# A change to a kernel

A Trainium2 kernel in Tile for eight cores. Each change is traced through the code before it is run; then its result is given, and at the end why.

## The inputs

From the reference program:

~~~python
kernel_name = 'mk_decoder_preln_d1_seqx_r4_38d478'
~~~

The reference program's inputs, by name, type and shape, before any split over the cores:

~~~text
x: bfloat16 [4, 512, 512]
ctx_1024: bfloat16 [4, 512, 256]
L0_attn_W_DKV_w: bfloat16 [128, 512]
L0_attn_W_DKV_b: bfloat16 [128]
L0_attn_W_UK_w: bfloat16 [2048, 128]
L0_attn_W_UK_b: bfloat16 [2048]
L0_attn_W_UV_w: bfloat16 [2048, 128]
L0_attn_W_UV_b: bfloat16 [2048]
L0_attn_W_KR_w: bfloat16 [64, 128]
L0_attn_W_KR_b: bfloat16 [64]
L0_attn_W_DQ_w: bfloat16 [384, 512]
L0_attn_W_DQ_b: bfloat16 [384]
L0_attn_W_UQ_w: bfloat16 [2048, 384]
L0_attn_W_UQ_b: bfloat16 [2048]
L0_attn_W_QR_w: bfloat16 [64, 128]
L0_attn_W_QR_b: bfloat16 [64]
L0_attn_W_O_w: bfloat16 [512, 2048]
L0_attn_W_O_b: bfloat16 [512]
L0_xattn_Wq: bfloat16 [128, 256]
L0_xattn_bq: bfloat16 [128]
L0_xattn_Wk: bfloat16 [128, 256]
L0_xattn_bk: bfloat16 [128]
L0_ffn_router_w: bfloat16 [8, 512]
L0_ffn_wg: bfloat16 [8, 512, 352]
L0_ffn_wu: bfloat16 [8, 512, 352]
L0_ffn_wd: bfloat16 [8, 352, 512]
L0_ffn_sg: bfloat16 [512, 704]
L0_ffn_su: bfloat16 [512, 704]
L0_ffn_sd: bfloat16 [704, 512]
~~~

## The kernel

This version passes the check below.

~~~python
import concourse.bass as bass
import concourse.tile as tile
from concourse import mybir
F32 = mybir.dt.float32
BF = mybir.dt.bfloat16
F16 = mybir.dt.float16
F32R = mybir.dt.float32r
ALU = mybir.AluOpType
ACT = mybir.ActivationFunctionType
AX = mybir.AxisListType
ALL8 = ("core_a", "core_b", "hbm")
BATCH = ("core_a", "core_b")
NH = 16
E, H = 8, 352
HS = 704
def input_shard_spec():
    return {
        "x": (BATCH, None, None),
        "ctx_1024": (BATCH, None, None),
        "L0_attn_W_UV_w": (ALL8, None),
        "L0_attn_W_UV_b": (ALL8,),
        "L0_attn_W_O_w": (None, ALL8),
    }
def kernel(tc, ins, outs):
    nc = tc.nc
    out = outs[0]
    I = {k.replace("L0_attn_", "").replace("L0_xattn_", "x").replace("L0_ffn_", "f"): v for k, v in ins.items()}
    from contextlib import ExitStack
    with ExitStack() as es:
        es.enter_context(nc.allow_non_contiguous_dma(reason="small bias columns"))
        sb = es.enter_context(tc.sbuf_pool(name="sb", bufs=1))
        wk = es.enter_context(tc.sbuf_pool(name="wk", bufs=2))
        ps = es.enter_context(tc.psum_pool(name="ps", bufs=2))
        off_pe = nc.tensor.snap((nc.tensor.partition_id() % 2) * 256)
        half_pl = nc.gpsimd.snap(nc.gpsimd.partition_id() % 2)
        wuq = sb.tile([128, NH, 384], BF, name="wuq", tag="wq")
        wuk = sb.tile([128, NH, 128], BF, name="wuk", tag="wuk")
        wuv = sb.tile([128, 2, 128], BF, name="wuv")
        wo = sb.tile([128, 4, 256], BF, name="wo")
        bq = sb.tile([128, NH], BF, name="bq")
        bv = sb.tile([128, 2], BF, name="bv")
        xraw = sb.tile([128, 4, 512], BF, name="xraw", tag="r4a")
        ctx = sb.tile([128, 4, 256], BF, name="ctx", tag="ctx")
        wdkv = sb.tile([128, 512], BF, name="wdkv")
        wdq = sb.tile([128, 3, 512], BF, name="wdq", tag="wdq")
        xbb = sb.tile([128, 2], BF, name="xbb")
        bo = sb.tile([128, 512], BF, name="bo")
        xwq = sb.tile([128, 256], BF, name="xwq")
        xwk = sb.tile([128, 256], BF, name="xwk")
        rw = sb.tile([8, 512], BF, name="rw")
        def pcol(v):
            return v[:].rearrange("(c p) -> p c", p=128)
        UQ = I["W_UQ_w"][:, :].rearrange("(h p) c -> p h c", p=128)
        UK = I["W_UK_w"][:, :].rearrange("(h p) c -> p h c", p=128)
        X = I["x"][0, :, :].rearrange("(t p) d -> p t d", p=128)
        bcol = sb.tile([128, 8], F32, name="bcol")
        nc.sync.dma_start(out=xraw[:, 0:2], in_=X[:, 0:2])
        nc.sync.dma_start(out=xraw[:, 2:4], in_=X[:, 2:4])
        nc.gpsimd.dma_start(out=bcol[:, 0:1], in_=pcol(I["W_DKV_b"]))
        nc.gpsimd.dma_start(out=bcol[:, 1:4], in_=pcol(I["W_DQ_b"]))
        nc.sync.dma_start(out=wdkv[:], in_=I["W_DKV_w"][:, :])
        nc.sync.dma_start(out=wdq[:], in_=I["W_DQ_w"][:, :].rearrange("(c p) d -> p c d", p=128))
        nc.sync.dma_start(out=wuk[:, 0:4], in_=UK[:, 0:4])
        nc.scalar.dma_start(out=bq[:], in_=pcol(I["W_UQ_b"]))
        nc.sync.dma_start(out=wuq[:, 0:4], in_=UQ[:, 0:4])
        nc.scalar.dma_start(out=bv[:], in_=pcol(I["W_UV_b"]))
        nc.sync.dma_start(out=wuk[:, 4:16], in_=UK[:, 4:16])
        nc.sync.dma_start(out=wo[:], in_=I["W_O_w"][:, :].rearrange("(c p) d -> p c d", p=128))
        nc.sync.dma_start(out=wuv[:], in_=I["W_UV_w"][:, :].rearrange("(h p) c -> p h c", p=128))
        nc.sync.dma_start(out=wuq[:, 4:8], in_=UQ[:, 4:8])
        nc.sync.dma_start(out=wuq[:, 8:12], in_=UQ[:, 8:12])
        nc.sync.dma_start(out=wuq[:, 12:16], in_=UQ[:, 12:16])
        nc.sync.dma_start(out=bo[:], in_=I["W_O_b"][:].partition_broadcast(128))
        nc.sync.dma_start(out=ctx[:], in_=I["ctx_1024"][0, :, :].rearrange("(t p) d -> p t d", p=128))
        nc.sync.dma_start(out=xwq[:], in_=I["xWq"][:, :])
        nc.sync.dma_start(out=xwk[:], in_=I["xWk"][:, :])
        nc.sync.dma_start(out=xbb[:, 0:1], in_=pcol(I["xbq"]))
        nc.sync.dma_start(out=xbb[:, 1:2], in_=pcol(I["xbk"]))
        nc.sync.dma_start(out=rw[:], in_=I["frouter_w"][:, :])
        sg = sb.tile([128, 4, HS], BF, name="sg")
        su = sb.tile([128, 4, HS], BF, name="su")
        sd = sb.tile([128, 6, 512], BF, name="sd")
        nc.sync.dma_start(out=sg[:], in_=I["fsg"][:, :].rearrange("(c p) h -> p c h", p=128))
        nc.sync.dma_start(out=su[:], in_=I["fsu"][:, :].rearrange("(c p) h -> p c h", p=128))
        nc.sync.dma_start(out=sd[:, 0:5, :], in_=I["fsd"][0:640, :].rearrange("(c p) d -> p c d", p=128))
        nc.sync.dma_start(out=sd[0:64, 5, :], in_=I["fsd"][640:704, :])
        EW = 2 * 4 * H + 3 * 512
        we = {}
        def load_expert(e, tag):
            w = sb.tile([128, EW], BF, name=f"we{e}", tag=tag)
            nc.sync.dma_start(out=w[:, 0:4 * H].rearrange("p (c h) -> p c h", c=4), in_=I["fwg"][e].rearrange("(c p) h -> p c h", p=128))
            nc.sync.dma_start(out=w[:, 4 * H:8 * H].rearrange("p (c h) -> p c h", c=4), in_=I["fwu"][e].rearrange("(c p) h -> p c h", p=128))
            nc.sync.dma_start(out=w[:, 8 * H:8 * H + 1024].rearrange("p (c d) -> p c d", c=2), in_=I["fwd"][e, 0:256, :].rearrange("(c p) d -> p c d", p=128))
            nc.sync.dma_start(out=w[0:96, 8 * H + 1024:], in_=I["fwd"][e, 256:352, :])
            we[e] = w
        for e in range(E - 1):
            load_expert(e, f"we{e}")
        idf = sb.tile([128, 128], F32, name="idf")
        nc.gpsimd.memset(idf[:], 0.0)
        nc.gpsimd.affine_select(out=idf[:], in_=idf[:], compare_op=ALU.not_equal, fill=1.0, base=0,
                                pattern=[[-1, 128]], channel_multiplier=1)
        idb = sb.tile([128, 128], BF, name="idb")
        idh = sb.tile([128, 128], F16, name="idh")
        ones = sb.tile([128, 128], F16, name="ones")
        nc.gpsimd.memset(ones[:], 1.0)
        nhalf = sb.tile([128, 4], F32, name="nhalf")
        nc.gpsimd.memset(nhalf[:], -0.5)
        def p_s():
            return ps.tile([128, 2, 512], F32, name="p_s", tag="s", bufs=2)
        def p_a():
            return ps.tile([128, 512], F32, name="p_a", tag="a", bufs=3)
        def p_ab():
            return ps.tile([128, 1024], BF, name="p_ab", tag="a", bufs=3)
        def p_t(dt):
            return ps.tile([128, 1024], dt, name="p_t", tag="t", bufs=1)
        mm = nc.tensor.matmul
        G8 = [list(range(8))]
        def ln_stats(srcs, name):
            nt = len(srcs)
            mv = sb.tile([128, nt, 2], F32, name=name + "_mv")
            ve = sb.tile([128, nt], F32, name=name + "_ve")
            rs = sb.tile([128, nt], F32, name=name + "_rs")
            for _ in ln_steps(srcs, mv, ve, rs):
                pass
            return mv, rs
        def ln_steps(srcs, mv, ve, rs):
            nt = len(srcs)
            for t, src in enumerate(srcs):
                st = wk.tile([128, 6], F32, name="bnst", bufs=4)
                nc.vector.bn_stats(out=st[:], in_=src)
                yield
                nc.vector.bn_aggr(out=mv[:, t, :], in_=st[:])
                yield
            nc.vector.tensor_scalar_add(ve[:], mv[:, :, 1], 1e-5)
            yield
            nc.gpsimd.tensor_tensor(out=rs[:], in0=ve[:], in1=nhalf[:, 0:nt], op=ALU.pow)
            yield
        def ln_begin(src, name):
            mv = sb.tile([128, 1, 2], F32, name=name + "_mv")
            ve = sb.tile([128, 1], F32, name=name + "_ve")
            rs = sb.tile([128, 1], F32, name=name + "_rs")
            return mv, rs, ln_steps([src], mv, ve, rs)
        ET = mybir.EngineType
        tiles = {}
        wdkvT = sb.tile([128, 4, 128], F32R, name="wdkvT", tag="wdkvT")
        wdqT = sb.tile([128, 4, 384], F32R, name="wdqT", tag="wdqT")
        xT = sb.tile([128, 4, 512], F32R, name="xT", tag="xT")
        cqT = sb.tile([128, 3, 256], F32R, name="cqT")
        ckvT = sb.tile([128, 512], F32R, name="ckvT")
        ckv = sb.tile([128, 4, 128], F16, name="ckv")
        qbs = sb.tile([128, NH], F32, name="qbs")
        scale = 1.0 / (128.0 ** 0.5)
        def st_wdkvT():
            pt = p_t(BF)
            for c in range(4):
                nc.tensor.transpose(pt[:, c * 128:(c + 1) * 128], wdkv[:, c * 128:(c + 1) * 128], idb[:])
            nc.scalar.copy(wdkvT[:].rearrange("p c k -> p (c k)"), pt[:, 0:512])
        def st_wdqT(g):
            pt = ps.tile([128, 2048], BF, name="p_w", tag="s", bufs=2)
            for k in range(2):
                for j in range(3):
                    c = g * 2 + k
                    nc.tensor.transpose(pt[:, (k * 3 + j) * 128:(k * 3 + j + 1) * 128], wdq[:, j, c * 128:(c + 1) * 128], idb[:])
            nc.scalar.copy(wdqT[:, g * 2:g * 2 + 2, :].rearrange("p c k -> p (c k)"), pt[:, 0:768])
        def st_xn(t, mv, rs, k):
            xn = sb.tile([128, 512], F32, name=f"l1_n{t}", tag=f"xn{t}")
            nc.vector.tensor_scalar(out=xn[:], in0=xraw[:, t, :], scalar1=mv[:, k, 0:1], scalar2=rs[:, k:k + 1],
                                    op0=ALU.subtract, op1=ALU.mult)
            return xn
        def st_xT(t, xn):
            p = p_a()
            for c in range(4):
                nc.tensor.transpose(p[:, c * 128:(c + 1) * 128], xn[:, c * 128:(c + 1) * 128], idf[:])
            dst, srcp = xT[:, :, t * 128:(t + 1) * 128], p[:].rearrange("p (c q) -> p c q", c=4)
            if t % 2 == 0:
                nc.vector.tensor_copy(dst, srcp)
            else:
                nc.scalar.copy(dst, srcp)
        def st_cq(j):
            p = p_a()
            for c in range(4):
                mm(p[:, 0:256], lhsT=wdqT[:, c, j * 128:(j + 1) * 128], rhs=xT[:, c, bass.ds(off_pe, 256)], start=(c == 0), stop=(c == 3))
            nc.scalar.activation(cqT[:, j, :], p[:, 0:256], ACT.Identity, bias=bcol[:, 1 + j:2 + j])
        def st_ckv():
            p = p_s()[:, 0, :]
            for c in range(4):
                mm(p, lhsT=wdkvT[:, c, :], rhs=xT[:, c, :], start=(c == 0), stop=(c == 3))
            nc.vector.tensor_scalar_add(ckvT[:], p, bcol[:, 0:1])
        def st_ckvn():
            p = p_a()
            for t in range(4):
                nc.tensor.transpose(p[:, t * 128:(t + 1) * 128], ckvT[:, t * 128:(t + 1) * 128].bitcast(F32), idf[:])
            nc.scalar.copy(ckv[:].rearrange("p t k -> p (t k)"), p[:])
        def st_qb(h0, h1):
            p = p_a()
            for h in range(h0, h1):
                mm(p[:, h:h + 1], lhsT=wuk[:, h, :], rhs=bq[:, h:h + 1], start=True, stop=True)
            nc.vector.tensor_scalar_mul(qbs[:, h0:h1], p[:, h0:h1], scale)
        def st_a(h):
            p = p_a()
            for c in range(3):
                mm(p[:, c * 128:(c + 1) * 128], lhsT=wuq[:, h, c * 128:(c + 1) * 128], rhs=wuk[:, h, :], start=True, stop=True)
            tiles["pA", h] = p
        def st_aev(h):
            p = tiles.pop(("pA", h))
            A = wk.tile([128, 384], F32R, name="A", bufs=4)
            if h % 2 == 0:
                nc.vector.tensor_copy(A[:], p[:, 0:384])
            else:
                nc.scalar.copy(A[:], p[:, 0:384])
            tiles["A", h] = A
        ctxT = sb.tile([128, 2, 512], BF, name="ctxT", tag="ctxT")
        xwT = sb.tile([128, 4, 128], BF, name="xwT")
        xqk = sb.tile([128, 2, 512], F32R, name="xqk")
        attT = sb.tile([128, 4, 512], F16, name="attT")
        def st_ctxT():
            nc.vector.tensor_copy(bcol[:, 4:6], xbb[:])
            pt = p_ab()
            for c in range(2):
                for t in range(4):
                    nc.tensor.transpose(pt[:, c * 512 + t * 128:c * 512 + (t + 1) * 128], ctx[:, t, c * 128:(c + 1) * 128], idb[:])
            nc.vector.tensor_copy(ctxT[:].rearrange("p c t -> p (c t)"), pt[:])
            pt = p_ab()
            for i, w in enumerate((xwq, xwk)):
                for c in range(2):
                    nc.tensor.transpose(pt[:, (i * 2 + c) * 128:(i * 2 + c + 1) * 128], w[:, c * 128:(c + 1) * 128], idb[:])
            nc.scalar.copy(xwT[:].rearrange("p c t -> p (c t)"), pt[:, 0:512])
        def st_xqk(i):
            p = p_a()
            for c in range(2):
                mm(p[:], lhsT=xwT[:, i * 2 + c, :], rhs=ctxT[:, c, :], start=(c == 0), stop=(c == 1))
            nc.scalar.activation(xqk[:, i, :], p[:], ACT.Identity, bias=bcol[:, 4 + i:5 + i])
        def st_xs(g):
            p = p_s()
            for k in range(2):
                m = g * 2 + k
                mm(p[:, k, :], lhsT=xqk[:, 0, m * 128:(m + 1) * 128], rhs=xqk[:, 1, :], start=True, stop=True)
            tiles["xs", g] = p
        def st_xt(g):
            P, _ = tiles.pop(("P", 100 + g))
            pt = p_t(F16)
            for n in range(4):
                for k in range(2):
                    nc.tensor.transpose(pt[:, n * 256 + k * 128:n * 256 + (k + 1) * 128], P[:, k, n * 128:(n + 1) * 128], idh[:])
            tiles["T", 100 + g] = pt
        def st_xev(g):
            pt = tiles.pop(("T", 100 + g))
            nc.vector.tensor_copy(attT[:, :, g * 256:(g + 1) * 256], pt[:].rearrange("p (n q) -> p n q", n=4))
        payB = sb.tile([128, 2 * 512 + 8], F16, name="payB")
        allB = sb.tile([128, 8, 2 * 512 + 8], F16, name="allB", tag="allB")
        woT = sb.tile([128, 2, 512], BF, name="woT", tag="ctx2")
        def st_woT():
            pt = p_t(BF)
            for h in range(2):
                for c in range(4):
                    nc.tensor.transpose(pt[:, h * 512 + c * 128:h * 512 + (c + 1) * 128], wo[:, c, h * 128:(h + 1) * 128], idb[:])
            nc.vector.tensor_copy(woT[:].rearrange("p h o -> p (h o)"), pt[:])
        def st_B(h):
            p = p_a()
            mm(p[:], lhsT=wuv[:, h, :], rhs=woT[:, h, :], start=True, stop=True)
            if h == 0:
                nc.scalar.copy(payB[:, h * 512:(h + 1) * 512], p[:])
            else:
                nc.vector.tensor_copy(payB[:, h * 512:(h + 1) * 512], p[:])
        def st_Bb():
            p = p_a()
            for c in range(4):
                for h in range(2):
                    mm(p[:, c:c + 1], lhsT=woT[:, h, c * 128:(c + 1) * 128], rhs=bv[:, h:h + 1], start=(h == 0), stop=(h == 1))
            nc.vector.tensor_copy(payB[:, 1024:1028], p[:, 0:4])
            nc.vector.tensor_tensor(out=payB[:, 1028:1032], in0=p[:, 0:4], in1=payB[:, 1024:1028], op=ALU.subtract)
        def st_Bsend():
            with tc.collective(replica_groups=G8, shared_outs=[allB[:]], sems=1) as cc:
                (sB,) = cc.sems
                cc.remote_dma_broadcast_einops(allB[:], payB[:], remote_sem=sB, repeat="R p f -> S p R f")
                cc.wait_inc(sB, 16, acquire=[allB[:]])
        obh = sb.tile([128, 2, 4], F16, name="obh")
        def st_obh():
            obs = sb.tile([128, 4], F32, name="obs")
            obp = sb.tile([128, 8, 4], F32, name="obp")
            nc.vector.tensor_tensor(out=obp[:], in0=allB[:, :, 1024:1028], in1=allB[:, :, 1028:1032], op=ALU.add)
            nc.vector.tensor_reduce(out=obs[:], in_=obp[:].rearrange("p r c -> p c r"), axis=AX.X, op=ALU.add)
            nc.vector.tensor_copy(obh[:, 0, :], obs[:])
            nc.vector.tensor_sub(obh[:, 1, :], obs[:], obh[:, 0, :])
        xbs = []
        def st_xb(t):
            xb = sb.tile([128, 512], F32, name=f"xb{t}", tag=f"xn{2 + t}")
            nc.gpsimd.tensor_tensor(out=xb[:], in0=xraw[:, bass.ds(half_pl * 2 + t, 1), :].rearrange("p a d -> p (a d)"), in1=bo[:], op=ALU.add)
            xbs.append(xb)
        UT = sb.tile([128, NH, 256], F16, name="UT", tag="xT")
        def st_q(h):
            p = p_a()
            A = tiles.pop(("A", h))
            for c in range(3):
                mm(p[:, 0:256], lhsT=A[:, c * 128:(c + 1) * 128], rhs=cqT[:, c, :], start=(c == 0), stop=(c == 2))
            qT = wk.tile([128, 256], F32R, name="qT", bufs=4)
            nc.scalar.activation(qT[:], p[:, 0:256], ACT.Identity, bias=qbs[:, h:h + 1], scale=scale)
            tiles["q", h] = qT
        def st_s(h):
            p = p_s()
            qT = tiles.pop(("q", h))
            for t in range(2):
                mm(p[:, t, :], lhsT=qT[:, t * 128:(t + 1) * 128], rhs=ckvT[:], start=True, stop=True)
            tiles["xs", h - 100] = p
        def st_soft(h):
            p = tiles.pop(("xs", h - 100))
            nmx = wk.tile([128, 2], F32, name="nmx", bufs=4)
            nc.vector.tensor_reduce(out=nmx[:], in_=p[:], axis=AX.X, op=ALU.max, negate=True)
            P = wk.tile([128, 2, 512], F16, name="P", bufs=5)
            den = wk.tile([128, 2], F32, name="den", bufs=4)
            for t in range(2):
                nc.scalar.activation(P[:, t, :], p[:, t, :], ACT.Exp, bias=nmx[:, t:t + 1], accum_out=den[:, t:t + 1])
            tiles["P", h] = (P, den)
        def st_norm(h):
            P, den = tiles["P", h]
            rden = wk.tile([128, 2], F32, name="rden", bufs=4)
            nc.vector.reciprocal(rden[:], den[:])
            for t in range(2):
                nc.gpsimd.tensor_scalar(out=P[:, t, :], in0=P[:, t, :], scalar1=rden[:, t:t + 1], scalar2=1.0, op0=ALU.mult, op1=ALU.mult)
        def st_t(h):
            P, _ = tiles.pop(("P", h))
            pt = p_t(F16)
            for n in range(4):
                for t in range(2):
                    nc.tensor.transpose(pt[:, n * 256 + t * 128:n * 256 + (t + 1) * 128], P[:, t, n * 128:(n + 1) * 128], idh[:])
            tiles["T", h] = pt
        def st_ev(h):
            PT = wk.tile([128, 4, 256], F16, name="PT", bufs=3)
            nc.vector.tensor_copy(PT[:].rearrange("p n q -> p (n q)"), tiles.pop(("T", h))[:])
            tiles["PT", h] = PT
        def st_u(h):
            PT = tiles.pop(("PT", h))
            p = p_a()
            for n in range(4):
                mm(p[:, 0:256], lhsT=ckv[:, n, :], rhs=PT[:, n, :], start=(n == 0), stop=(n == 3))
            tiles["U", h] = p
        def st_uev(h):
            nc.scalar.copy(UT[:, h, :], tiles.pop(("U", h))[:, 0:256])
        rwT = sb.tile([128, 4, 8], BF, name="rwT")
        def st_rwT():
            pt = p_ab()
            for c in range(4):
                nc.tensor.transpose(pt[:, c * 8:(c + 1) * 8], rw[:, c * 128:(c + 1) * 128], idb[0:8, 0:8])
            nc.scalar.copy(rwT[:].rearrange("p c e -> p (c e)"), pt[:, 0:32])
        x1 = sb.tile([128, 2, 512], F32, name="x1", tag="wdqT")
        x2 = sb.tile([128, 2, 512], F32, name="x2", tag="wuk")
        x1T = sb.tile([128, 4, 256], F16, name="x1T", tag="wdq")
        x2T = sb.tile([128, 4, 256], F16, name="x2T", tag="wdkvT")
        x2n = [None, None]
        pO = {}
        def st_o(t, h0, h1):
            if h0 == 0:
                pO[t] = p_s()
            for h in range(h0, h1):
                r, hl = h // 2, h % 2
                mm(pO[t][:, 0, :], lhsT=UT[:, h, t * 128:(t + 1) * 128], rhs=allB[:, r, hl * 512:(hl + 1) * 512], start=(h == 0), stop=False)
            if h1 == NH:
                for k in range(2):
                    for c in range(4):
                        mm(pO[t][:, 0, c * 128:(c + 1) * 128], lhsT=obh[:, k, c:c + 1].to_broadcast([128, 128]), rhs=idh[:], start=False, stop=(k == 1 and c == 3))
                nc.vector.tensor_tensor(out=x1[:, t, :], in0=pO[t][:, 0, :], in1=xbs[t][:], op=ALU.add)
        def ln_norm(src, t, tag, mv, rs):
            xn = sb.tile([128, 512], F16, name=f"{tag}_n{t}", tag=f"xn{t}")
            nc.vector.tensor_scalar(out=xn[:], in0=src, scalar1=mv[:, 0, 0:1], scalar2=rs[:, 0:1], op0=ALU.subtract, op1=ALU.mult)
            return xn
        def ln_T(xn, t, xnT):
            pt = p_t(F16)
            for c in range(4):
                nc.tensor.transpose(pt[:, c * 128:(c + 1) * 128], xn[:, c * 128:(c + 1) * 128], idh[:])
            nc.scalar.copy(xnT[:, :, t * 128:(t + 1) * 128], pt[:, 0:512].rearrange("p (c q) -> p c q", c=4))
        l2 = {}
        def ln2_end(t, mv, rs):
            mrs = sb.tile([128, 1], F32, name=f"l2_mrs{t}")
            nc.vector.scalar_tensor_tensor(out=mrs[:], in0=mv[:, :, 0], scalar=-1.0, in1=rs[:], op0=ALU.mult, op1=ALU.mult)
            x1c = sb.tile([128, 512], F32, name=f"x1c{t}", tag=f"xn{2 + t}")
            nc.scalar.activation(x1c[:], x1[:, t, :], ACT.Identity, bias=mrs[:])
            l2[t] = (rs, x1c)
        def st_x1T(t):
            p = p_a()
            for c in range(4):
                nc.tensor.transpose(p[:, c * 128:(c + 1) * 128], x1[:, t, c * 128:(c + 1) * 128], idf[:])
            nc.scalar.copy(x1T[:, :, t * 128:(t + 1) * 128], p[:].rearrange("p (c q) -> p c q", c=4))
        def st_apply(t):
            rs, x1c = l2[t]
            p = p_a()
            for n in range(4):
                mm(p[:], lhsT=x1T[:, n, t * 128:(t + 1) * 128], rhs=attT[:, n, :], start=(n == 0), stop=(n == 3))
            nc.vector.scalar_tensor_tensor(out=x2[:, t, :], in0=p[:], scalar=rs[:, 0:1], in1=x1c[:], op0=ALU.mult, op1=ALU.add)
        CAP = 128
        SCH = [(o, min(128, HS - o)) for o in range(0, HS, 128)]
        KCH = [(0, 128), (128, 128), (256, 96)]
        iota1 = sb.tile([128, CAP], F16, name="iota1")
        upper = sb.tile([128, 128], F16, name="upper")
        gate = sb.tile([128, 2, E], F32, name="gate")
        posm = sb.tile([128, 2, E], F32, name="posm")
        msk = sb.tile([128, 2, E], F16, name="msk")
        res = sb.tile([128, 2, 2, 256], BF, name="res", tag="r4a")
        F = {}
        def st_consts():
            ii = sb.tile([128, CAP], mybir.dt.int32, name="ii")
            nc.gpsimd.iota(ii[:], pattern=[[1, CAP]], base=1, channel_multiplier=0)
            nc.gpsimd.tensor_copy(iota1[:], ii[:])
            nc.gpsimd.memset(upper[:], 1.0)
            nc.gpsimd.affine_select(out=upper[:], in_=upper[:], compare_op=ALU.is_gt, fill=0.0, base=0,
                                    pattern=[[1, 128]], channel_multiplier=-1)
        def st_router():
            p = p_a()
            lg = p[:, 0:2 * E].rearrange("p (t e) -> p t e", t=2)
            for t in range(2):
                for c in range(4):
                    mm(lg[:, t, :], lhsT=x2T[:, c, t * 128:(t + 1) * 128], rhs=rwT[:, c, :], start=(c == 0), stop=(c == 3))
            nm = sb.tile([128, 2], F32, name="nm")
            nc.vector.tensor_reduce(out=nm[:], in_=lg, axis=AX.X, op=ALU.max, negate=True)
            ex = sb.tile([128, 2, E], F32, name="ex")
            sm = sb.tile([128, 2], F32, name="sm")
            for t in range(2):
                nc.scalar.activation(ex[:, t, :], lg[:, t, :], ACT.Exp, bias=nm[:, t:t + 1], accum_out=sm[:, t:t + 1])
            rsm = sb.tile([128, 2], F32, name="rsm")
            nc.vector.reciprocal(rsm[:], sm[:])
            gs = sb.tile([128, 2, E], F32, name="gs")
            top = sb.tile([128, 2, 8], F32, name="top")
            for t in range(2):
                nc.vector.tensor_scalar_mul(gs[:, t, :], ex[:, t, :], rsm[:, t:t + 1])
                nc.vector.max(out=top[:, t, :], in_=gs[:, t, :])
            for t in range(2):
                nc.vector.tensor_scalar(out=msk[:, t, :], in0=gs[:, t, :], scalar1=top[:, t, 1:2], scalar2=1.0, op0=ALU.is_ge, op1=ALU.mult)
            F["gs"] = gs
        def st_gate():
            gs = F["gs"]
            mk = sb.tile([128, 2, E], F32, name="mk")
            dm = sb.tile([128, 2], F32, name="dm")
            nc.vector.tensor_tensor(out=mk[:], in0=gs[:], in1=msk[:], op=ALU.mult)
            nc.vector.tensor_reduce(out=dm[:], in_=mk[:], axis=AX.X, op=ALU.add)
            nc.vector.tensor_scalar_add(dm[:], dm[:], 1e-20)
            rdm = sb.tile([128, 2], F32, name="rdm")
            nc.vector.reciprocal(rdm[:], dm[:])
            for t in range(2):
                nc.vector.tensor_scalar_mul(gate[:, t, :], mk[:, t, :], rdm[:, t:t + 1])
        def st_pos():
            p = p_a()
            ps3 = p[:, 0:3 * E].rearrange("p (t e) -> p t e", t=3)
            mm(ps3[:, 0, :], lhsT=upper[:], rhs=msk[:, 0, :], start=True, stop=True)
            mm(ps3[:, 1, :], lhsT=upper[:], rhs=msk[:, 1, :], start=True, stop=False)
            mm(ps3[:, 1, :], lhsT=ones[:], rhs=msk[:, 0, :], start=False, stop=True)
            for t in range(2):
                mm(ps3[:, 2, :], lhsT=ones[:], rhs=msk[:, t, :], start=(t == 0), stop=(t == 1))
            cmx = sb.tile([128, 1], F32, name="cmx")
            cmi = sb.tile([128, 1], mybir.dt.int32, name="cmi")
            F["cmi"] = cmi
            nc.vector.scalar_tensor_tensor(out=posm[:], in0=ps3[:, 0:2, :], scalar=1.0, in1=msk[:], op0=ALU.add, op1=ALU.mult)
            nc.vector.tensor_reduce(out=cmx[:], in_=ps3[:, 2, :], axis=AX.X, op=ALU.max)
            nc.vector.tensor_copy(cmi[:], cmx[:])
        def st_count():
            F["cnt"] = nc.values_load(F["cmi"][0:1, 0:1], engines=[ET.PE, ET.DVE, ET.Activation, ET.Pool], min_val=0, max_val=256)
        def st_overflow(e0, e1):
            with tc.If(F["cnt"] > CAP, preferred_fallthrough_block=True):
                late = wk.tile([128, 2, E], F32, name="late", bufs=1)
                nc.vector.scalar_tensor_tensor(out=late[:], in0=posm[:], scalar=float(CAP), in1=gate[:], op0=ALU.is_gt, op1=ALU.mult)
                for e in range(e0, e1):
                    w = we[e]
                    acts = []
                    for j, (o, n) in enumerate(KCH):
                        p = p_a()
                        for i in range(2):
                            for c in range(4):
                                b = i * 4 * H + c * H + o
                                mm(p[0:n, i * 256:(i + 1) * 256], lhsT=w[:, b:b + n], rhs=x2T[:, c, :], start=(c == 0), stop=(c == 3))
                        ac = wk.tile([128, 256], BF, name="ac", tag="sl", bufs=3)
                        nc.scalar.activation(ac[0:n, :], p[0:n, 0:256], ACT.Silu)
                        nc.vector.tensor_tensor(out=ac[0:n, :], in0=p[0:n, 256:512], in1=ac[0:n, :], op=ALU.mult)
                        acts.append(ac)
                    p = p_s()
                    for t in range(2):
                        for j, (o, n) in enumerate(KCH):
                            mm(p[:, t, :], lhsT=acts[j][0:n, t * 128:(t + 1) * 128], rhs=w[0:n, 8 * H + j * 512:8 * H + (j + 1) * 512], start=(j == 0), stop=(j == 2))
                        nc.vector.scalar_tensor_tensor(out=x2[:, t, :], in0=p[:, t, :], scalar=late[:, t, e:e + 1], in1=x2[:, t, :], op0=ALU.mult, op1=ALU.add)
        def st_S(e0, e1):
            for t in range(2):
                if e0 == 0:
                    F["S", t] = wk.tile([128, E, CAP], F16, name="S", tag="P", bufs=5)
            for e in range(e0, e1):
                for t in range(2):
                    nc.vector.tensor_scalar(out=F["S", t][:, e, :], in0=iota1[:], scalar1=posm[:, t, e:e + 1], scalar2=1.0, op0=ALU.is_equal, op1=ALU.mult)
        def st_G():
            for t in range(2):
                F["G", t] = wk.tile([128, E, CAP], F16, name="G", tag="P", bufs=5)
            for e in range(E):
                for t in range(2):
                    nc.gpsimd.tensor_scalar(out=F["G", t][:, e, :], in0=iota1[:], scalar1=posm[:, t, e:e + 1], scalar2=gate[:, t, e:e + 1], op0=ALU.is_equal, op1=ALU.mult)
        def st_GT(g):
            pt = p_t(F16)
            for k in range(4):
                for t in range(2):
                    nc.tensor.transpose(pt[:, k * 256 + t * 128:k * 256 + (t + 1) * 128], F["G", t][:, g * 4 + k, :], idh[:])
            GT = wk.tile([128, 4, 256], F16, name="GT", tag="PT", bufs=3)
            nc.vector.tensor_copy(GT[:].rearrange("p e q -> p (e q)"), pt[:])
            F["GT", g] = GT
        def st_shared_up(j):
            o, n = SCH[j]
            if j == 0:
                F["sa"] = wk.tile([128, len(SCH), 256], BF, name="sact", bufs=1)
            p = p_a()
            for i, w in enumerate((sg, su)):
                for c in range(4):
                    mm(p[0:n, i * 256:(i + 1) * 256], lhsT=w[:, c, o:o + n], rhs=x2T[:, c, :], start=(c == 0), stop=(c == 3))
            sl = wk.tile([128, 384], BF, name="sl", bufs=3)
            nc.scalar.activation(sl[0:n, 0:256], p[0:n, 0:256], ACT.Silu)
            nc.vector.tensor_tensor(out=F["sa"][0:n, j, :], in0=p[0:n, 256:512], in1=sl[0:n, 0:256], op=ALU.mult)
        def st_shared_down(hc):
            for t in range(2):
                if hc == 1 or t == 0:
                    p = p_a()
                F["acc", hc, t] = p[:, t * 256:(t + 1) * 256] if hc == 0 else p[:, 0:256]
                for j, (o, n) in enumerate(SCH):
                    mm(F["acc", hc, t], lhsT=F["sa"][0:n, j, t * 128:(t + 1) * 128], rhs=sd[0:n, j, hc * 256:(hc + 1) * 256],
                       start=(j == 0 and (t == 0 or hc == 1)), stop=False)
        def st_gather(e):
            p = p_a()
            for c in range(4):
                for t in range(2):
                    mm(p[:, c * 128:(c + 1) * 128], lhsT=x2n[t][:, c * 128:(c + 1) * 128], rhs=F["S", t][:, e, :], start=(t == 0), stop=(t == 1))
            xe = wk.tile([128, 4, CAP], F16, name="xe", tag="A", bufs=4)
            nc.vector.tensor_copy(xe[:].rearrange("p c s -> p (c s)"), p[:])
            F["xe", e] = xe
        def st_up(e):
            w, xe = we[e], F["xe", e]
            p = p_s()
            for i in range(2):
                for j in range(3):
                    for c in range(4):
                        o = i * 4 * H + c * H + j * 128
                        mm(p[:, i, j * 128:(j + 1) * 128], lhsT=w[:, o:o + 128], rhs=xe[:, c, :], start=(c == 0), stop=(c == 3))
            sl = wk.tile([128, 384], BF, name="sl", bufs=3)
            nc.scalar.activation(sl[:], p[:, 0, 0:384], ACT.Silu)
            nc.vector.tensor_tensor(out=F["act"][:, e, :], in0=p[:, 1, 0:384], in1=sl[:], op=ALU.mult)
        def st_down(hc, e, k):
            w = we[e]
            p = p_s() if k % 3 < 2 else ps.tile([128, 1, 512], F32, name="p_y", tag="t", bufs=1)
            for j, (o, n) in enumerate(KCH):
                d0 = 8 * H + j * 512 + hc * 256
                mm(p[:, 0, 0:256], lhsT=F["act"][0:n, e, j * 128:(j + 1) * 128], rhs=w[0:n, d0:d0 + 256], start=(j == 0), stop=(j == 2))
            y = F["y"][:, hc, e, :]
            if e % 2 == 0:
                nc.scalar.copy(y, p[:, 0, 0:256])
            else:
                nc.vector.tensor_copy(y, p[:, 0, 0:256])
        def st_scatter(hc, e, t):
            mm(F["acc", hc, t], lhsT=F["GT", e // 4][:, e % 4, t * 128:(t + 1) * 128], rhs=F["y"][:, hc, e, :], start=False,
               stop=(e == E - 1 and (t == 1 or hc == 1)))
        def st_res(hc, t):
            nc.vector.tensor_tensor(out=res[:, hc, t, :], in0=F["acc", hc, t], in1=x2[:, t, hc * 256:(hc + 1) * 256], op=ALU.add)
        def ffn():
            st_router()
            st_shared_up(0)
            st_shared_up(1)
            st_pos()
            st_S(0, 2)
            st_shared_up(2)
            st_gate()
            st_G()
            st_shared_up(3)
            F["act"] = sb.tile([128, E, 384], BF, name="eact", tag="wdqT")
            F["y"] = sb.tile([128, 2, E, 256], BF, name="ey", tag="xT")
            st_gather(0)
            st_shared_up(4)
            st_gather(1)
            st_S(2, 4)
            st_shared_up(5)
            for e in range(E):
                st_up(e)
                if e + 2 < E:
                    st_gather(e + 2)
                if e in (0, 2):
                    st_S(e + 4, e + 6)
                if e == 4:
                    st_GT(0)
                if e == 5:
                    st_GT(1)
                if e == 3:
                    st_count()
                if e == 4:
                    st_overflow(0, 4)
            st_overflow(4, 8)
            st_shared_down(0)
            for e in range(E):
                st_down(0, e, e)
                if e >= 1:
                    for t in range(2):
                        st_scatter(0, e - 1, t)
            for t in range(2):
                st_scatter(0, E - 1, t)
            for t in range(2):
                st_res(0, t)
            st_shared_down(1)
            for e in range(E):
                st_down(1, e, e)
            for t in range(2):
                for e in range(E):
                    st_scatter(1, e, t)
                st_res(1, t)
        def output():
            every = sb.tile([128, 8 * 1024], BF, name="every", tag="allB")
            ov = out[:, :, :].rearrange("b (h t p) d -> p (b h) t d", h=2, t=2)
            pieces = [(0, 512, res[:, 0].rearrange("p t d -> p (t d)")), (4096, 256, res[:, 1, 0]), (6144, 256, res[:, 1, 1])]
            evs = [every[:, off:off + 8 * n].rearrange("p (r f) -> p r f", r=8) for off, n, _ in pieces]
            with tc.collective(replica_groups=G8, shared_outs=evs, sems=3) as cc:
                sems = cc.sems
                for k, (_, _, src) in enumerate(pieces):
                    cc.remote_dma_broadcast_einops(evs[k], src, remote_sem=sems[k], repeat="R p f -> S p R f")
                for k in range(3):
                    cc.wait_inc(sems[k], 16, acquire=[evs[k]])
            for t in range(2):
                nc.sync.dma_start(out=ov[:, :, t, 0:256], in_=evs[0][:, :, t * 256:(t + 1) * 256])
            for t in range(2):
                nc.sync.dma_start(out=ov[:, :, t, 256:512], in_=evs[1 + t])
        with tc.manual_schedule(engines={ET.PE, ET.DVE, ET.Activation, ET.Pool}):
            def warm(n):
                pw = p_a()
                for i in range(n):
                    mm(pw[:, 0:128], lhsT=ones[:], rhs=ones[:], start=True, stop=True)
            warm(34)
            nc.vector.tensor_copy(idb[:], idf[:])
            nc.vector.tensor_copy(idh[:], idf[:])
            st01 = ln_stats([xraw[:, t, :] for t in (0, 1)], "l10")
            st23 = ln_stats([xraw[:, t, :] for t in (2, 3)], "l11")
            st_wdkvT()
            st_wdqT(0)
            st_wdqT(1)
            xn = {}
            for g, (mv, rs) in enumerate((st01, st23)):
                for k in range(2):
                    xn[2 * g + k] = st_xn(2 * g + k, mv, rs, k)
            for t in range(4):
                st_xT(t, xn[t])
            st_qb(0, 4)
            st_a(0)
            st_aev(0)
            for j in range(3):
                st_cq(j)
            st_ckv()
            st_q(0)
            for h in (1, 2):
                st_a(h)
                st_aev(h)
            st_q(1)
            items = list(range(8)) + [100, 101] + list(range(8, NH))
            n_it = len(items)
            def at(j):
                return items[j] if 0 <= j < n_it else None
            for i in range(n_it + 4):
                it, i1, i3, i4 = at(i), at(i - 1), at(i - 3), at(i - 4)
                own = it is not None and it < 100
                if own:
                    st_s(it)
                elif it is not None:
                    st_xs(it - 100)
                if own and it + 2 < NH:
                    st_q(it + 2)
                if i4 is not None:
                    if i4 < 100:
                        st_ev(i4)
                        st_u(i4)
                        st_uev(i4)
                    else:
                        st_xev(i4 - 100)
                if own and it + 3 < NH:
                    st_a(it + 3)
                    if (it + 3) % 2 == 1:
                        st_aev(it + 3)
                if i3 is not None:
                    if i3 < 100:
                        st_t(i3)
                    else:
                        st_xt(i3 - 100)
                if it is not None:
                    st_soft(it)
                if i == 2:
                    st_Bsend()
                if i1 is not None:
                    st_norm(i1)
                if own and it + 3 < NH and (it + 3) % 2 == 0:
                    st_aev(it + 3)
                if i == 0:
                    st_qb(4, 16)
                    st_ckvn()
                if i == 1:
                    st_woT()
                    st_B(0)
                    st_B(1)
                    st_Bb()
                if i == 5:
                    st_ctxT()
                    st_rwT()
                if i == 6:
                    st_xqk(0)
                if i == 7:
                    st_xqk(1)
                if i == 13:
                    st_consts()
                if i == 14:
                    st_xb(0)
                if i == 15:
                    st_xb(1)
                if i == 17:
                    st_obh()
                if i == 18:
                    st_o(0, 0, 6)
                if i == 19:
                    st_o(0, 6, 12)
                if i == 20:
                    st_o(1, 0, 6)
                if i == 21:
                    st_o(0, 12, 15)
            st_o(0, 15, 16)
            mv, rs, st = ln_begin(x1[:, 0, :], "l2_0")
            for _ in st:
                pass
            st_o(1, 6, 11)
            st_x1T(0)
            ln2_end(0, mv, rs)
            st_o(1, 11, 16)
            mv2, rs2, st2 = ln_begin(x1[:, 1, :], "l2_1")
            next(st2)
            st_apply(0)
            mv3, rs3, st3 = ln_begin(x2[:, 0, :], "l3_0")
            next(st2)
            next(st2)
            next(st3)
            next(st2)
            next(st3)
            st_x1T(1)
            next(st3)
            ln2_end(1, mv2, rs2)
            next(st3)
            warm(22)
            st_apply(1)
            warm(22)
            x2n[0] = ln_norm(x2[:, 0, :], 0, "l3", mv3, rs3)
            mv4, rs4, st4 = ln_begin(x2[:, 1, :], "l3_1")
            for _ in st4:
                pass
            ln_T(x2n[0], 0, x2T)
            warm(18)
            x2n[1] = ln_norm(x2[:, 1, :], 1, "l3", mv4, rs4)
            ln_T(x2n[1], 1, x2T)
            load_expert(E - 1, "wq")
            ffn()
        output()
~~~

## The check

Each version is built for the chip and then run in the instruction-level simulator with its race detector on. The run must end, and the outputs must be finite and agree with the reference within bounds. A version can fail by a data race, a semaphore race, a deadlock, NaN or inf, wrong values, a read of memory that it has not written, or a refusal by the build. The simulator fills memory that was never written with NaN and refuses most reads of bytes that still belong to an earlier tile. Tile gives a tile its slot at its first write; tiles of one tag take their slots in the order in which the code first writes them, while other ready work may be reordered; a deadlock over slots is found when the kernel is built.

## Change 1, to the kernel above

~~~diff
--- before.py
+++ after.py
@@ -578,10 +578,9 @@
                     st_GT(1)
                 if e == 3:
                     st_count()
-                if e == 4:
-                    st_overflow(0, 4)
+            st_overflow(0, 4)
+            st_shared_down(0)
             st_overflow(4, 8)
-            st_shared_down(0)
             for e in range(E):
                 st_down(0, e, e)
                 if e >= 1:
~~~

### Trace

1. The diff, hunk by hunk.
 - Inside the `for e in range(E)` loop, `if e == 4: st_overflow(0, 4)` is removed. That call touches register `F["cnt"]`, `late` (bufs=1), tag "sl" (bufs=3), PSUM tags "a" (3) and "s" (2), and `x2`.
 - `st_overflow(0, 4)` is added after the loop, ahead of everything else there.
 - `st_shared_down(0)` now stands between the two overflow calls. It writes one "a" tile that holds `F["acc", 0, 0]` and `F["acc", 0, 1]`, and reads `F["sa"]` and `sd`.
 - No shape, index or semaphore number changes.

2. Moved `st_overflow(0, 4)`: are its inputs still there?
 - It reads `F["cnt"]`, set by `st_count()` at e=3; `posm` and `gate`, from `st_pos` and `st_gate`; `x2T`; and `we[0..3]`. Nothing rewrites any of these in trips e=5 to 7.
 - Those trips run `st_up(5..7)`, `st_gather(7)` and `st_GT(1)`. `st_gather` reads `x2n` and `F["S", t]`, not `x2`.
 - So the overflow update of `x2` can come later with no change of value. The first later reader of `x2` outside the overflow calls is `st_res(0, t)`, which still follows both calls. Closed.

3. SBUF slots of the moved call.
 - `late` has one slot. The first call's last use is the `scalar=late[:, t, e:e + 1]` of e=3, and the second call writes its own `late` afterwards.
 - "sl" has three slots. The last `sl` before the call belongs to `st_up(7)`, whose final reader is the DVE multiply into `F["act"]`. The call then takes three `ac` per expert. They are freed by that expert's down matmuls, before the next expert's first `ac`. Closed.

4. `st_shared_down(0)`, its own matmuls.
 - At t=0, `p = p_a()`. With j=0, `start` is true, so the bits of that bank are cleared and columns 0–255 are written; j=1..5 accumulate.
 - At t=1 the same `p`, columns 256–511, gets `start` false. The Trainium skill's PSUM page says a matmul without `first_mm` overwrites where the bit is clear, so j=0 overwrites and j=1..5 add.
 - `F["sa"]` is complete after `st_shared_up(5)`. For j=5, n=64, and `sd[0:64, 5]` is loaded. Closed.

5. Does the second overflow disturb the open group in `acc`?
 - Its matmuls use `start=(c == 0)` and `start=(j == 0)`, which clear whole banks. An "a" tile is 512 fp32, 2 KiB, one bank. An "s" tile is two banks. In total 3 + 2·2 + 1 = 8 banks.
 - `acc` is a live tile until `st_res(0, 1)`, so no other tile shares its bank, and the clears fall elsewhere. The skill's zero region is only the bank that holds the output.
 - The bits of `acc` therefore stay set, and `st_scatter(0, e, t)` with `start=False` accumulates as before. Whether the branch is taken or not, `acc` is the same. Closed.

6. Can the second overflow get its "a" slots while `acc` holds one?
 - Experts 4..7 with three KCH pieces make 12 tiles of tag "a". Each is written by 8 matmuls, read by the Silu on ScalarE and by the DVE multiply, then free.
 - With `acc` in slot X, slots Y and Z remain. Piece 0 takes Y and piece 1 takes Z. Piece 2 needs Y, freed by piece 0's multiply, which precedes it in the code and waits on nothing later. The middle and last trips repeat this.
 - Would piece 2 be forced onto X? Under a strict rotation it would wait for `st_res(0, 1)`, which stands after the block, and that would be a cycle. Slots come from a free pool, so Y serves. Closed on that rule; it is the one place where a hang could arise.

7. Tag "s" in the second overflow.
 - `p_s()` is taken once per expert, with two slots, and is freed by the two `x2` updates. `acc` is not in this tag. The last `st_up` has its tile read before `st_down(0, 0, 0)` needs one.
 - `st_down` uses tags "s" and "t" only, so nothing more is asked of "a" until `st_shared_down(1)`. That follows `st_res(0, t)` and needs two slots. Closed.

8. Cross-engine order.
 - PE writes `acc` before the block, accumulates after it, and DVE reads it in `st_res`. All of these are tracked accesses to one tile.
 - The `x2` updates on DVE inside the block and the DVE reads in `st_res` are tracked too. Keeping the block a discrete unit does not require `acc` to be finished.
 - No collective or hand-written semaphore lies in this span. Closed.

9. Weighing. Values, banks and SBUF slots hold on both branches. The riskiest new access is the run of 12 "a" tiles in `st_overflow(4, 8)` while `acc` keeps a slot. It closes through `nc.vector.tensor_tensor(out=ac[0:n, :], ...)`, which frees each piece, given two free slots. The residual risk is a slot deadlock at build. The forecast is a pass.

Verdict before the run: it passes the check (chance of passing: 72 in 100).

### Result

The version deadlocked.

~~~text
concourse.bass_interp.DeadlockException: Deadlock detected!
Tile p_a_2091 (needed by I-2088, BassTileConditionalBlock from kernel.py::456) is waiting for a slot of tag 'a' of pool 'ps' (bufs=3); only 1 of that tag's slots is held (by p_a_2075), but this control-flow block can't start until as many are free as its body uses.
If the tiles on a line above must be live at the same time, raise bufs= for their tag or give some of them another tag.
Core 0, ins I-2272, InstMatmult from kernel.py::541 deadlocked waiting for instruction I-2263, InstMatmult from kernel.py::475 to start in instruction I-2272
Core 0, ins I-2272, InstMatmult from kernel.py::541 deadlocked waiting for instruction I-2088, BassTileConditionalBlock from kernel.py::456 to start in instruction I-2272
Core 0, ins I-2273, InstMatmult from kernel.py::541 deadlocked waiting for instruction I-2272, InstMatmult from kernel.py::541 to start in instruction I-2273
Core 0, ins I-2273, InstMatmult from kernel.py::541 deadlocked waiting for instruction I-2263, InstMatmult from kernel.py::475 to start in instruction I-2273
Core 0, ins I-2274, InstMatmult from kernel.py::541 deadlocked waiting for instruction I-2273, InstMatmult from kernel.py::541 to start in instruction I-2274
Core 0, ins I-2275, InstTensorCopy from kernel.py::544 deadlocked waiting for instruction I-2274, InstMatmult from kernel.py::541 to complete in instruction I-2275
Core 0, ins I-2275, InstTensorCopy from kernel.py::544 deadlocked waiting for instruction I-2263, InstMatmult from kernel.py::475 to start in instruction I-2275
Core 0, ins I-2275, InstTensorCopy from kernel.py::544 deadlocked waiting for instruction I-2088, BassTileConditionalBlock from kernel.py::456 to start in instruction I-2275
Core 0, ins I-2277, InstMatmult from kernel.py::541 deadlocked waiting for instruction I-2
~~~

## Trying a fix

The message says block I-2088 cannot start: its body uses all three slots of tag "a", and p_a_2075 holds one. The number fits `st_shared_down(0)`: tile 2075, then 2 x 6 matmuls, then I-2088, the If of `st_overflow(4, 8)`. That tile is `acc`, read last by `st_res(0, t)`, after the downs and scatters queued behind the block, whose first matmuls are I-2272 to I-2274. The cycle closes. The change's `st_shared_down(0)` line set it off. Step 6 asked only for a slot per piece; a block needs its body's slots free at its start. The fix here is a body that asks nothing of "a". Taking the pieces from tag "s", idle in both slots at both calls, keeps the new order; all eight PSUM banks are taken, so a fourth "a" slot has no room.

~~~diff
--- before.py
+++ after.py
@@ -461,5 +461,5 @@
                     acts = []
                     for j, (o, n) in enumerate(KCH):
-                        p = p_a()
+                        p = p_s()[:, 0, :]
                         for i in range(2):
                             for c in range(4):
~~~

The block now uses only tag "s" in PSUM: 4 tiles per expert, 16 per call, over two slots. Each piece is freed by its multiply, and each down tile by its `x2` updates, before a later tile needs the slot. The `st_up` tiles end before the first call, and `acc` keeps its "a" slot untouched. PSUM stays at 8 banks. The remaining risk is a hidden fault of the open `acc` group across the If; it looks small. Chance of passing: 88 in 100.

The patched version passed the check.

The pass confirms that the second block can start while `acc` keeps its "a" slot; the version was not run on a chip. The patch cures the fault and keeps the change's order. It gives up room inside the block, where pieces and down tiles now share two "s" slots. "Its body uses all three slots" is an inference: the message prints no such count.

## Why change 1 failed

The deciding rule comes from the message: a control-flow block "can't start until as many are free as its body uses". It waits for the slots of a tag to be free before its first instruction, so reuse inside the body cannot begin with fewer. Before the change both overflow blocks stood ahead of `st_shared_down(0)`, and no accumulator was open when either had to start.

On a chip. The build stops while the instructions are being ordered, so no program exists and nothing reaches a chip.

The trace in hindsight. Step 6 went wrong. It named the right tile and tag and saw that "slots Y and Z remain", then let the 12 tiles pass through two slots. That left out that the block can't start until as many slots are free as its body uses, so the free pool closed nothing.

Step 8 repeats the error: "Keeping the block a discrete unit does not require `acc` to be finished." It did here, because the block's body also drew on the tag of `acc`. The patched version removes that demand, and `acc` may then stay open across the block.

The printed code gave the material: `bufs=3`, three `p_a()` pieces per expert under `tc.If`, and one `acc` tile whose last reader is `st_res(0, 1)`, behind the block. The line by which step 9 closes the risk, the DVE multiply that frees each piece, runs inside a block that never starts.

To carry over. When a change places a `tc.If` block between the first write and the last read of a tile that the block's body does not touch, add that tile's slot to the slots the whole body uses of its tag, and compare with `bufs`. Reuse inside the body does not bring its need down to what is left: here its 12 tiles of the tag could not start with two slots free of three. Count the body's tiles only up to `bufs`: before the change the same 12 tiles fitted into three slots.
